# A change to a kernel

A Trainium2 kernel in raw Bass. Each change is traced through the code before it is run; then its result is given, and at the end why.

## The inputs

From the reference program:

~~~python
kernel_name = 'mk_macaron_d2_jaxref_r8_0cad33'
~~~

The reference program's inputs, by name, type and shape:

~~~text
L0_attn_x: float32 [4, 256, 512]
L0_attn_wq: float32 [512, 512]
L0_attn_wk: float32 [512, 128]
L0_attn_wv: float32 [512, 128]
L0_attn_wo: float32 [512, 512]
L0_ffn_gate_w: float32 [8, 512]
L0_ffn_base_w: float32 [512, 512]
L0_ffn_base_b: float32 [512]
L0_ffn_lora_A: float32 [8, 16, 512]
L0_ffn_lora_B: float32 [8, 512, 16]
L1_attn_in_proj_w: float32 [18560, 512]
L1_attn_conv_w: float32 [10240, 1, 4]
L1_attn_conv_b: float32 [10240]
L1_attn_dt_bias: float32 [128]
L1_attn_D: float32 [128]
L1_attn_norm_w: float32 [8192]
L1_attn_out_proj_w: float32 [512, 8192]
L1_ffn_W_gate: float32 [1376, 512]
L1_ffn_W_up: float32 [1376, 512]
L1_ffn_W_down: float32 [512, 1376]
~~~

## The kernel

This version passes the check below. Parts that the changes do not touch are left out, as marked.

~~~python
from contextlib import ExitStack
import numpy as np
import concourse.bass as bass
from concourse import mybir
ALU = mybir.AluOpType
ACT = mybir.ActivationFunctionType
F32 = mybir.dt.float32
F32R = mybir.dt.float32r
BF16 = mybir.dt.bfloat16
AX = mybir.AxisListType
P = 128
B, S, D = 4, 256, 512
KC = D // P
NT = B * S // P
EPS = 1e-5
# ... lines 16 to 18 left out
NH, NKV, HD = 32, 8, 16
NQKV = (NH + 2 * NKV) * HD
F = 1376
NF = -(-F // P)
MH, MP, NG, NST = 128, 64, 8, 128
INTER = MH * MP
TPG = INTER // NG // P
GROUP = INTER // NG
SLOTA, SLOTB = 6, 4
C_ID, C_MASK, C_NEG, C_A, C_IOTA, C_COS, C_SIN = 0, 128, 512, 640, 768, 776, 808
C_POW = 840
C_LOW = 848
C_END = 976
# ... lines 32 to 35 left out
def build(nc, x_in, w0_in, b0_in, lb_in, wqkv_in, wo_in, fa_in, fb_in, ma_in, mb_in, dtw_in, chp_in, cst_in, out):
    ctx = ExitStack()
    top = [-(-nc.sbuf_base // 64) * 64]
    def place(name, shape, dt, at=None):
        size = int(np.prod(shape[1:])) * (2 if dt == BF16 else 4)
        where = top[0] if at is None else at
        t = nc.alloc_sbuf_tensor_at(name, shape, dt, offset=where)
        if at is None:
            top[0] += -(-size // 32) * 32
        assert where + size <= nc.sbuf_usable_end, name
        return t
    x = place("x", [P, NT, D], F32)
    xTh = place("xTh", [P, KC, NT * P], F32R)
    xTl = place("xTl", [P, KC, NT * P], F32R)
    cst = place("cst", [P, C_END], F32)
    chp = place("chp", [P, CP_END], F32)
    work = place("work", [P, 2, D], F32)
# ... lines 53 to 58 stand in the diff
    slotB_at = top[0]
    wBh = place("wBh", [P, SLOTB, 512], F32R)
    wBl = place("wBl", [P, SLOTB, 512], F32R)
    rawA = place("rawA", [P, SLOTA, 512], F32, slotA_at + SLOTA * 512 * 4)
    rawB = place("rawB", [P, SLOTB, 512], F32, slotB_at + SLOTB * 512 * 4)
# ... lines 64 to 123 left out
    oacc = place("oacc", [P, NT, D], F32)
# ... lines 125 to 139 left out
    yTh = place("yTh", [P, 2, NT * P], F32R)
    yTl = place("yTl", [P, 2, NT * P], F32R)
    sq = place("sq", [P, NT * P], F32)
    sqt = place("sqt", [P, 512], F32)
    ss = place("ss", [P, NT], F32)
    rstd = place("rstd", [P, NT], F32)
# ... lines 146 to 148 left out
    ps = ctx.enter_context(nc.psum_tensor("ps", [P, 8, 512], F32))
# ... lines 150 to 152 left out
    ones = cst[:, C_MASK + P:C_MASK + P + 1]
    low = cst[:, C_LOW:C_LOW + P]
    def sem(name):
        return ctx.enter_context(nc.semaphore(name))
# ... lines 157 to 165 left out
    x_new = sem("x_tile_updated")
    ln_var, ln_rstd, ln_norm, ln_tp, ln_hi, ln_lo = (
        sem(n) for n in ("ln_variance", "ln_rstd", "ln_normalized", "ln_transposed", "ln_hi", "ln_lo"))
# ... lines 169 to 173 left out
        sem(n) for n in ("a_projected", "a_v_ready", "a_rope_ready", "a_qk_transposed", "a_qT_ready", "a_kT_ready"))
    a_qh, a_ql, a_kh, a_kl, a_pt2 = (
        sem(n) for n in ("a_q_hi", "a_q_lo", "a_k_hi", "a_k_lo", "a_probsT_second_ready"))
    a_s, a_nm, a_exp, a_rc, a_p, a_tr, a_pt, a_pv, a_ohi, a_olo, a_o = (
        sem(n) for n in ("a_scores", "a_negmax", "a_exp", "a_recip", "a_probs", "a_probs_transposed", "a_probsT_ready",
                         "a_pv", "a_out_hi", "a_out_lo", "a_out_projected"))
    rawA_s = [sem(f"rawA_loaded{i}") for i in range(SLOTA)]
    rawB_s = [sem(f"rawB_loaded{i}") for i in range(SLOTB)]
    A_hi, A_lo, B_hi, B_lo = (sem(n) for n in ("wA_hi", "wA_lo", "wB_hi", "wB_lo"))
    f_gu, f_g, f_h, f_hh, f_hl = (
        sem(n) for n in ("f_gate_up", "f_silu", "f_hidden", "f_hidden_hi", "f_hidden_lo"))
    m_dtp, m_dts, m_dtd, m_dtt, m_dA, m_cst, m_csf, m_end, m_u, m_wdt, m_erow, m_ctt, m_ctok, m_scr = (
        sem(n) for n in ("m_dt_product", "m_dt_act", "m_dt_ready", "m_dt_transposed", "m_dA", "m_cumsum", "m_cs_ready",
                         "m_to_chunk_end", "m_chunk_end_decay", "m_end_weights", "m_start_decay", "m_cs_transposed",
                         "m_cs_tokens", "m_scratch_written"))
    m_dttok = sem("m_dt_tokens")
    m_in, m_acc, m_tap, m_conv, m_gate = (
        sem(n) for n in ("m_in_product", "m_conv_start", "m_conv_taps", "m_conv_silu", "m_gate_silu"))
    m_cb, m_cbm, m_exp, m_s, m_tr, m_xdt = (
        sem(n) for n in ("m_cb_product", "m_cb_masked", "m_exp", "m_s", "m_x_transposed", "m_xdt"))
    m_rows = [sem(f"m_rows_loaded{i}") for i in range(2)]
    m_y, m_yx, m_yg, m_yhi, m_ylo, m_sq, m_ss, m_out, m_osum = (
        sem(n) for n in ("m_y", "m_y_skip", "m_y_gated", "m_y_hi", "m_y_lo", "m_sq", "m_sumsq", "m_out_product",
                         "m_out_summed"))
    m_sqt = sem("m_square")
# ... lines 199 to 204 stand in the diff
    A0M = 2 * 2 * NF
    A0G = A0M + 1
    NA_G = 2 + 2 * TPG
    A0F = A0G + NG * NA_G
    B0G = 2 * NF
    B0F = B0G + NG * TPG
    GCH = 2 * NA_G
    XCH = 4 + 2 * TPG
    OB = 2 * NF
    DN = [0, OB + NT * NG * TPG // 2]
    FREE = 2
# ... lines 216 to 221 stand in the diff
        return (k, t) if t < NT else (k + 1, t - NT)
    def ln_steps(i, k):
        steps = {1 + j: (k, AHEAD + j) for j in range(NT - AHEAD)}
        if i == 0:
            steps.update({NF + 2 + j: (k + 1, j) for j in range(AHEAD)})
        return steps
    block = ctx.enter_context(nc.Block())
    def next_step(v, g):
        return (v + 1, g) if v < TPG - 1 else (0, g + 1)
# ... lines 231 to 243 left out
    def _(sp):
# ... lines 245 to 265 left out
        def load_B(n, src, g=0, per=0):
# ... lines 267 to 269 left out
            elif m >= B0G or per:
                sp.wait_ge(m_out, g * (NT * per // 2) + OB + NT * ((m - B0G) // 2 + 1))
            elif m >= 0:
                sp.wait_ge(m_out, m + 1)
# ... lines 274 to 285 left out
        def mamba_B(i, g):
            src = mb_in[g * TPG + i] if isinstance(g, int) else mb_in[bass.ds(g * TPG + i, 1)].squeeze(0)
            load_B(B0G + i, src, g, TPG)
        def mamba_rows(v, g):
            k = g * TPG + v
            if not (isinstance(k, int) and k < 2):
                sp.wait_ge(m_y, 2 * (k - 1) + FREE)
            h = slice(2 * k, 2 * k + 2) if isinstance(k, int) else bass.ds(2 * k, 2)
            sp.dma_start(eb[:, v % 2, :, :, :], scr[h].partition_broadcast(P)).then_inc(m_rows[v % 2], 16)
# ... lines 295 to 302 stand in the diff
        swiglu_loads(0, 0, True)
        load_A(A0M, dtw_in)
        for i in range(6):
            mamba_A(i, 0)
# ... lines 307 to 312 left out
        sp.wait_ge(m_scr, 32)
        mamba_rows(0, 0)
        step(0, 0)
        for g in range(NG - 1):
# ... lines 317 to 323 stand in the diff
        for t in range(NT):
            sp.wait_ge(x_new, XB[5] + NT + t + 1)
            sp.dma_start(ot[:, t, :], x[:, t, :]).then_inc(out_s, 16)
        sp.wait_ge(out_s, 16 * NT)
    @block.gpsimd
    def _(pool):
        nc.gpsimd.memset(vv[:, :, :, :], 0.0).then_inc(pads, 1)
        def layer_rstd(k, t):
            pool.wait_ge(ln_var, 8 * k + t + 1)
            s = t % 2
            nc.gpsimd.tensor_tensor(brs[:, s:s + 1], brs[:, s:s + 1], cst[:, C_POW:C_POW + 1],
                                    ALU.pow).then_inc(ln_rstd, 1)
# ... lines 336 to 343 left out
        nc.gpsimd.tensor_scalar(bh[:, :], bh[:, :], 0.5, None, ALU.mult).then_inc(const_b, 1)
        pool.wait_ge(const_b, 1)
        def bias(i, k):
# ... lines 347 to 388 left out
        for n in range(16 * B):
# ... lines 390 to 398 left out
            nc.gpsimd.tensor_tensor(sl, sl, r, ALU.mult).then_inc(a_p, 1)
            if b + 1 < B and 3 <= s < 7:
                key_lo(b + 1, s - 3)
        def lo_A(n, g=0, per=0):
            pool.wait_ge(A_hi, g * per + n + 1)
            slot = n % SLOTA
            nc.gpsimd.tensor_tensor(wAl[:, slot, :], rawA[:, slot, :], wAh[:, slot, :].bitcast(F32),
                                    ALU.subtract).then_inc(A_lo, 1)
        def lo_B(n, g=0, per=0):
            pool.wait_ge(B_hi, g * per + n + 1)
            slot = n % SLOTB
            nc.gpsimd.tensor_tensor(wBl[:, slot, :], rawB[:, slot, :], wBh[:, slot, :].bitcast(F32),
                                    ALU.subtract).then_inc(B_lo, 1)
        for t in range(3):
            layer_rstd(2, t)
# ... lines 414 to 422 stand in the diff
                if s + 2 < 2 * NF or i == 0:
                    lo_A(a0 + 2 * (s + 2))
                    lo_A(a0 + 2 * (s + 2) + 1)
                if s + 1 < 2 * NF:
                    lo_B(b0 + s + 1)
                if s == NF and i == 0:
                    layer_rstd(k + 1, 0)
                    layer_rstd(k + 1, 1)
# ... lines 431 to 441 left out
        def square(v, g, p):
            pool.wait_ge(m_yg, 2 * (g * TPG + v) + p + 1 + FREE)
            half = slice(512 * p, 512 * p + 512)
            y = gt[:, v % 2, half]
            if v == 0:
                pool.wait_ge(m_ss, g + FREE)
                nc.gpsimd.tensor_tensor(sq[:, half], y, y, ALU.mult).then_inc(m_sq, 1)
            else:
                k = g * 2 * (TPG - 1) + 2 * (v - 1) + p + 1
                pool.wait_ge(m_sq, 2 * (g * TPG + v) + p + FREE)
                nc.gpsimd.tensor_tensor(sqt[:, :], y, y, ALU.mult).then_inc(m_sqt, 1)
                pool.wait_ge(m_sqt, k)
                nc.gpsimd.tensor_tensor(sq[:, half], sq[:, half], sqt[:, :], ALU.add).then_inc(m_sq, 1)
        def rstd_of(g):
            pool.wait_ge(m_var, g + 1 + FREE)
            nc.gpsimd.tensor_tensor(rstd[:, :], ss[:, :], cst[:, C_POW:C_POW + NT],
                                    ALU.pow).then_inc(m_rstd, 1)
# ... lines 459 to 475 stand in the diff
        pool.sem_inc(m_rstd, FREE)
        step(0, 0, first=True)
        step(1, 0)
        for g in range(NG - 1):
            for v in range(2, TPG):
# ... lines 481 to 489 stand in the diff
        def layer_hi(k, t, bank):
            act.wait_ge(ln_tp, 8 * k + t + 1)
            nc.scalar.activation(xTh[:, :, t * P:(t + 1) * P], ps[:, bank, :].rearrange("p (k t) -> p k t", k=KC),
                                 ACT.Copy).then_inc(ln_hi, 1)
# ... lines 494 to 502 left out
        for j in range(4):
            nc.scalar.activation(negb[:, j, :], cst[:, C_NEG:C_NEG + P], ACT.Copy).then_inc(act_step, 1)
        def hi_A(n, g=0, per=0):
            act.wait_ge(rawA_s[n % SLOTA], g * (16 * per // SLOTA) + after_slot_fill(n, SLOTA))
            nc.scalar.activation(wAh[:, n % SLOTA, :], rawA[:, n % SLOTA, :], ACT.Copy).then_inc(A_hi, 1)
        def hi_B(n, g=0, per=0):
            act.wait_ge(rawB_s[n % SLOTB], g * (16 * per // SLOTB) + after_slot_fill(n, SLOTB))
            nc.scalar.activation(wBh[:, n % SLOTB, :], rawB[:, n % SLOTB, :], ACT.Copy).then_inc(B_hi, 1)
        def experts(i, k):
            for t in range(-1, NT + AHEAD - 1):
# ... lines 513 to 520 left out
                if 0 <= t < NT:
                    act.wait_ge(l0_max, 8 * i + t + 1)
                    nc.scalar.activation(e2[:, t % 2, :], v8[:, t % 2, 0:1], ACT.Exp, bias=v8[:, t % 2, 1:2],
                                         scale=-1.0).then_inc(l0_exp, 1)
# ... lines 525 to 567 left out
        for n in range(N + LAG + 2):
# ... lines 569 to 583 left out
            if n < 16 * B:
# ... lines 585 to 592 left out
                for j in range(4):
                    nc.scalar.activation(probs(n)[:, 0:nk, j, :],
                                         ps[:, bank:bank + nk, j * P:(j + 1) * P], ACT.Exp,
                                         bias=nm[:, n % 2, j:j + 1], scale=HD ** -0.5,
                                         accum_out=sm[:, n % RS, j:j + 1]).then_inc(a_exp, 1)
                if b + 1 < B and 3 <= s < 7:
                    key_hi(b + 1, s - 3)
# ... lines 600 to 608 stand in the diff
                    hi_A(a0 + 2 * (s + 2))
                    hi_A(a0 + 2 * (s + 2) + 1)
                if s + 1 < 2 * NF:
                    hi_B(b0 + s + 1)
# ... lines 613 to 619 left out
                if s >= 2:
                    act.wait_ge(m_out, DN[i] + s - 1)
# ... lines 622 to 657 left out
        def conv_start(g, c, slot):
# ... lines 659 to 663 left out
            nc.scalar.activation(work[:, k % 2, :], ps[:, c % 3, :], ACT.Identity, bias=param(slot, c // 2, 4),
                                 scale=param(slot, c // 2, 3)).then_inc(m_acc, 1)
        def conv_silu(g, c):
            k = conv_index(0, c)
            tile, half = c // 2, slice(512 * (c % 2), 512 * (c % 2) + 512)
# ... lines 669 to 687 left out
        def spans(v, g, p):
            k = g * TPG + v
            act.wait_ge(m_rows[v % 2], 16 * (g * (TPG // 2) + v // 2 + 1))
            for h in range(2):
                for t in range(4 * p, 4 * p + 4):
                    start = gc1[:, t, h:h + 1] if v == 0 else gc0[:, t, 2 * v + h:2 * v + h + 1]
                    last = nc.scalar.activation(eb[:, v % 2, h, t, :], eb[:, v % 2, h, t, :], ACT.Relu, bias=start,
                                                scale=-1.0)
            last.then_inc(m_neg, 1)
        def decay_exp(v, g, p):
            act.wait_ge(m_neg, 2 * (g * TPG + v) + p + 1)
            e = eb[:, v % 2, :, 4 * p:4 * p + 4, :].rearrange("p h t q -> p h (t q)")
            nc.scalar.activation(e, e, ACT.Exp, scale=-1.0).then_inc(m_exp, 1)
        def y_hi(g, v, p):
            k = g * TPG + v
            act.wait_ge(m_yg, 2 * k + p + 1 + FREE)
            act.wait_ge(m_out, g * (NT * TPG // 2) + OB + NT * (v // 2) - 4 + 4 * p)
            half = slice(512 * p, 512 * p + 512)
            nc.scalar.activation(yTh[:, v % 2, half], gt[:, v % 2, half], ACT.Copy,
                                 scale=param(0, 2 + 2 * v, 6)).then_inc(m_yhi, 1)
        def step(v, g, last=False, first=False):
            gn, todo = step_chunks(v, g, last)
            conv = [c for c in todo if c < 4 or (c // 2) % 2 == 0]
            gate = [c for c in todo if c not in conv]
            slot = 0
            tiles = step_tiles(v, last)
            if v == 0:
                act.wait_ge(m_yhi, 2 * g * TPG + FREE)
            for i in tiles[:len(tiles) // 2]:
                hi_A(A0G + i, g, NA_G)
            if v == 0:
# ... lines 719 to 736 stand in the diff
            conv_start(gn, conv[1], slot)
            for i in tiles[len(tiles) // 2:]:
                hi_A(A0G + i, g, NA_G)
            if len(conv) > 2:
                conv_silu(gn, conv[0])
                conv_start(gn, conv[2], slot)
                conv_silu(gn, conv[1])
# ... lines 744 to 753 left out
            else:
# ... lines 755 to 757 left out
                y_hi(g, v, 0)
            gate_silu(gn, gate[0])
            if len(conv) == 2:
                y_hi(g, v, 1)
            gate_silu(gn, gate[1])
            decay_exp(*vn, 0)
            decay_exp(*vn, 1)
# ... lines 765 to 770 stand in the diff
        conv_start(0, 1, 1)
        for a in range(2):
            act.wait_ge(m_dtt, a + 1)
            nc.scalar.activation(dtt[:, 4 * a:4 * a + 4, :], ps[:, 6 + a, :].rearrange("p (t h) -> p t h", t=4),
# ... lines 775 to 808 left out
        act.sem_inc(m_yhi, FREE)
        step(0, 0, first=True)
        step(1, 0, first=True)
        for g in range(NG - 1):
            for v in range(2, TPG):
# ... lines 814 to 821 stand in the diff
        count = [0]
        def link(ins):
            count[0] += 1
            ins.then_inc(dve_step, 1)
            dve.wait_ge(dve_step, count[0])
        def layer_stats(k, t):
            s = t % 2
            if k == 0:
                dve.wait_ge(x_in_s[t], 16)
            else:
                dve.wait_ge(x_new, XB[k] + t + 1)
            link(nc.vector.bn_stats(bst[:, s, :], x[:, t, :]))
            link(nc.vector.bn_aggr(bmv[:, s, :], bst[:, s, :]))
            nc.vector.tensor_scalar(brs[:, s:s + 1], bmv[:, s, 1:2], EPS, None, ALU.add).then_inc(ln_var, 1)
        def layer_norm(k, t):
            s = t % 2
            dve.wait_ge(ln_rstd, 8 * k + t + 1)
            if 8 * k + t >= 2:
                dve.wait_ge(ln_tp, 8 * k + t - 1)
            nc.vector.tensor_scalar(work[:, s, :], x[:, t, :], bmv[:, s, 0:1], brs[:, s:s + 1],
                                    ALU.subtract, ALU.mult).then_inc(ln_norm, 1)
        def layer_lo(k, t, bank):
            dve.wait_ge(ln_hi, 8 * k + t + 1)
            cols = slice(t * P, (t + 1) * P)
            nc.vector.tensor_tensor(xTl[:, :, cols], ps[:, bank, :].rearrange("p (k t) -> p k t", k=KC),
                                    xTh[:, :, cols].bitcast(F32), ALU.subtract).then_inc(ln_lo, 1)
        def layer(k, first, end, bank, update=None):
            for t in range(first, end + 2):
                if update and t < NT:
                    update(t)
                if t < NT:
                    layer_stats(k, t)
                if first <= t - 1 < NT:
                    layer_norm(k, t - 1)
                if t - 2 >= first:
                    layer_lo(k, t - 2, bank + t % 2)
# ... lines 858 to 943 left out
        def attention():
# ... lines 945 to 962 left out
            for n in range(N + LAG + 4):
# ... lines 964 to 993 left out
                if n >= LAG + 4 and (n - LAG - 4) % 8 == 7:
                    t = (n - LAG - 4) // 8
                    dve.wait_ge(a_o, t + 1)
                    nc.vector.tensor_tensor(x[:, t, :], ps[:, 0, :], x[:, t, :], ALU.add).then_inc(x_new, 1)
        attention()
# ... lines 999 to 1014 stand in the diff
                    dve.wait_ge(f_hl, n - 1)
                nc.vector.tensor_tensor(hs[:, n % 2, :], ps[:, 2 * (n % 2) + 1, :], gs[:, n % 2, :],
                                        ALU.mult).then_inc(f_h, 1)
                if s in steps:
                    layer_lo(*steps[s], 2 - 2 * (n % 2))
# ... lines 1020 to 1032 left out
                if s % NF == NF - 1:
                    dve.wait_ge(m_out, DN[i] + s + 1)
# ... lines 1035 to 1058 left out
        def taps(g, c, which=(1, 2, 3)):
            n, k = conv_index(g, c), conv_index(0, c)
            acc = work[:, k % 2, :].rearrange("p (b l) -> p b l", b=2)
            src = ps[:, c % 3, :].rearrange("p (b l) -> p b l", b=2)
            for j in which:
                if j == 1:
                    dve.wait_ge(m_acc, n + 1)
                else:
                    dve.wait_ge(m_tap, 3 * n + j - 1)
                nc.vector.scalar_tensor_tensor(out=acc[:, :, j:S], in0=src[:, :, 0:S - j],
                                               scalar=param(g, c // 2, 3 - j), in1=acc[:, :, j:S],
                                               op0=ALU.mult, op1=ALU.add).then_inc(m_tap, 1)
# ... lines 1071 to 1076 left out
        def scale_x(v, g, p):
            k = g * TPG + v
            dve.wait_ge(m_tr, 2 * k + p + 1)
            h = slice(2 * k, 2 * k + 2) if isinstance(g, int) else bass.ds(2 * k, 2)
            src = ps[:, TBANK[p], :].rearrange("p (t h d) -> p t h d", t=4, h=2)
            nc.vector.tensor_tensor(xdt[:, 4 * p:4 * p + 4, :].rearrange("p t (h d) -> p t h d", h=2), src,
                                    dtt[:, 4 * p:4 * p + 4, h].unsqueeze(3).to_broadcast([P, 4, 2, MP]), ALU.mult)
            nc.vector.tensor_tensor(xo[:, 2 * p:2 * p + 2, :].rearrange("p t (h d) -> p t h d", h=2), src[:, 0:4:2],
                                    wdt[:, 2 * p:2 * p + 2, h].unsqueeze(3).to_broadcast([P, 2, 2, MP]),
                                    ALU.mult).then_inc(m_xdt, 1)
        def decay_off(v, g, p):
            k = g * TPG + v
            dve.wait_ge(m_rows[v % 2], 16 * (g * (TPG // 2) + v // 2 + 1))
            if v == 0:
                dve.wait_ge(m_cbm, B * (g + 1))
            e = eb[:, v % 2, :, NT + 2 * p:NT + 2 * p + 2, :].rearrange("p h t q -> p h (t q)")
            w = cbO[:, 2 * p:2 * p + 2, :].rearrange("p t q -> p (t q)")
            nc.vector.tensor_tensor(e, e, w.unsqueeze(1).to_broadcast([P, 2, 2 * P]), ALU.mult)
        def decay(v, g, p):
            dve.wait_ge(m_exp, 2 * (g * TPG + v) + p + 1)
            e = eb[:, v % 2, :, 4 * p:4 * p + 4, :].rearrange("p h t q -> p h (t q)")
            w = cbD[:, 4 * p:4 * p + 4, :].rearrange("p t q -> p (t q)")
            nc.vector.tensor_tensor(e, e, w.unsqueeze(1).to_broadcast([P, 2, 4 * P]), ALU.mult).then_inc(m_s, 1)
        def skip(g, v, p):
            k = 2 * (g * TPG + v) + p
            half = slice(512 * p, 512 * p + 512)
            dve.wait_ge(m_y, k + 1 + FREE)
            nc.vector.scalar_tensor_tensor(out=xc[:, v % 2, half], in0=xc[:, v % 2, half],
                                           scalar=param(g, 2 + 2 * v, 5), in1=ps[:, YBANK[p], :], op0=ALU.mult,
                                           op1=ALU.add).then_inc(m_yx, 1)
        def gate(g, v, p):
            k = 2 * (g * TPG + v) + p
            half = slice(512 * p, 512 * p + 512)
            dve.wait_ge(m_yx, k + 1 + FREE)
            dve.wait_ge(m_gate, k + 1)
            nc.vector.tensor_tensor(gt[:, v % 2, half], xc[:, v % 2, half], gt[:, v % 2, half],
                                    ALU.mult).then_inc(m_yg, 1)
        def y_lo(g, v, p):
            half = slice(512 * p, 512 * p + 512)
            dve.wait_ge(m_yhi, 2 * (g * TPG + v) + p + 1 + FREE)
            nc.vector.scalar_tensor_tensor(out=yTl[:, v % 2, half], in0=gt[:, v % 2, half],
                                           scalar=param(g, 2 + 2 * v, 6), in1=yTh[:, v % 2, half].bitcast(F32),
                                           op0=ALU.mult, op1=ALU.subtract).then_inc(m_ylo, 1)
        def update(g, t):
            if t % 4 == 0:
                dve.wait_ge(m_rstd, g + 1 + FREE)
            dve.wait_ge(m_osum, 32 * g + 24 + t + 1 + FREE)
            nc.vector.scalar_tensor_tensor(out=x[:, t, :], in0=oacc[:, t, :], scalar=rstd[:, t:t + 1],
                                           in1=x[:, t, :], op0=ALU.mult, op1=ALU.add).then_inc(x_new, 1)
        def evacuate(v, g, t):
            j = v // 2
            done = 8 * j + t + 1
            dve.wait_ge(m_out, g * (NT * TPG // 2) + OB + done)
            if j == 0:
                if not (isinstance(g, int) and g == 0):
                    update(g - 1, t)
                    dve.wait_ge(x_new, g * NT + XB[4] + t + 1)
                nc.vector.tensor_copy(oacc[:, t, :], ps[:, OBANK[t % 3], :]).then_inc(m_osum, 1)
            else:
                dve.wait_ge(m_osum, 32 * g + done - 8 + FREE)
                nc.vector.tensor_tensor(oacc[:, t, :], ps[:, OBANK[t % 3], :], oacc[:, t, :],
                                        ALU.add).then_inc(m_osum, 1)
        def mean_square(g, bank):
# ... lines 1140 to 1157 stand in the diff
                if v == 0:
                    mean_square(g - 1, 4)
            skip(g, v, 0)
            gate(g, v, 0)
            skip(g, v, 1)
            gate(g, v, 1)
            if len(conv) > 2:
                taps(gn, conv[2])
            y_lo(g, v, 0)
            if len(conv) > 2:
                taps(gn, conv[3])
            y_lo(g, v, 1)
            if len(conv) > 2:
                taps(gn, conv[4])
# ... lines 1172 to 1191 stand in the diff
        nc.vector.tensor_tensor(dA[:, :, :], dtt[:, :, :],
                                cst[:, C_A:C_A + MH].unsqueeze(1).to_broadcast([P, NT, MH]),
                                ALU.mult).then_inc(m_dA, 1)
        dve.wait_ge(m_u, 1)
        nc.vector.tensor_tensor(wdt[:, :, :], wdt[:, :, :], dtt[:, 0:NT:2, :], ALU.mult).then_inc(m_wdt, 1)
        for c in range(2, 6):
            taps(0, c)
        for b in range(B):
            mask_cb(0, b)
        dve.sem_inc(m_yg, FREE)
        dve.sem_inc(m_ylo, FREE)
        dve.sem_inc(m_yx, FREE)
        dve.sem_inc(m_osum, FREE)
# ... lines 1205 to 1209 left out
        decay(0, 0, 0)
        decay(0, 0, 1)
        step(0, 0, first=True)
        step(1, 0)
        step(2, 0)
        for g in range(NG - 1):
            for v in range(3, TPG):
# ... lines 1217 to 1224 stand in the diff
        def mm(o, l, r, start, end, **kw):
            return nc.tensor.matmul(o, l, r, start=start, stop=end, **kw)
        def product(o, lh, ll, rh, rl, start=True, end=True, **kw):
            passes = [(a, b) for l, r in ((lh, rh), (lh, rl), (ll, rh)) for a, b in zip(l, r)]
            for n, (a, b) in enumerate(passes):
                last = mm(o, a, b, start and n == 0, end and n == len(passes) - 1, **kw)
            return last
        def layer_transpose(k, t, bank, single):
            pe.wait_ge(ln_norm, 8 * k + t + 1)
            need = 8 * k + t + (0 if single else -1)
            if need >= 1:
                pe.wait_ge(ln_lo, need)
            for kc in range(KC):
                last = nc.tensor.transpose(ps[:, bank, kc * P:(kc + 1) * P], work[:, t % 2, kc * P:(kc + 1) * P], ident)
            last.then_inc(ln_tp, 1)
        def xT(t):
            cols = slice(t * P, (t + 1) * P)
# ... lines 1242 to 1286 left out
        def attention():
# ... lines 1288 to 1321 left out
            for n in range(N + LAG + 3):
# ... lines 1323 to 1340 left out
                if n >= LAG + 1 and (n - LAG - 1) % 4 == 3 and n - LAG - 1 < N:
# ... lines 1342 to 1349 left out
                    for q, (kc, par) in enumerate(terms):
                        for j in range(4):
                            cols = slice(HD, 3 * HD) if par == 0 else slice(0, 2 * HD)
# ... lines 1353 to 1369 left out
                if n >= LAG + 3 and (n - LAG - 3) % 8 == 7:
                    t = (n - LAG - 3) // 8
                    pe.wait_ge(a_olo, 2 * t + 2)
                    if t >= 1:
                        pe.wait_ge(x_new, XB[2] + t)
# ... lines 1375 to 1379 left out
        def wA(n):
            s = n % SLOTA
            v = [w[:, s, :].rearrange("p (k c) -> p k c", k=KC) for w in (wAh, wAl)]
            return [v[0][:, kc, :] for kc in range(KC)], [v[1][:, kc, :] for kc in range(KC)]
# ... lines 1384 to 1392 stand in the diff
                    half = s // NF
                    if s % NF == 0:
                        pe.wait_ge(ln_lo, 8 * k + 4 + 4 * half)
# ... lines 1396 to 1400 left out
                    for u in range(2):
# ... lines 1402 to 1404 left out
                        cols = slice(512 * half, 512 * half + 512)
# ... lines 1406 to 1411 left out
                if s >= 1:
                    m = s - 1
                    nb = b0 + m
# ... lines 1415 to 1419 left out
                    for q in range(4):
                        cols = slice(q * P, (q + 1) * P)
# ... lines 1422 to 1426 left out
        def in_chunk(g, c):
            tile, half = c // 2, c % 2
# ... lines 1429 to 1442 left out
            cols = slice(512 * half, 512 * half + 512)
            return product(ps[:, c % 3, :], wh, wl, [xTh[:, kc, cols] for kc in range(KC)],
                           [xTl[:, kc, cols] for kc in range(KC)])
        def chunk(g, c):
            in_chunk(g, c).then_inc(m_in, 1)
# ... lines 1448 to 1458 left out
        def transposes(v, g, p):
            k = g * TPG + v
            pe.wait_ge(m_conv, g * XCH + 4 + 2 * v + p + 1)
            if not (isinstance(k, int) and k == 0):
                pe.wait_ge(m_yx, 2 * k + p - 1 + FREE)
            for t in range(4):
                cols = slice((4 * p + t) * P, (4 * p + t + 1) * P)
                last = nc.tensor.transpose(ps[:, TBANK[p], t * P:(t + 1) * P], xc[:, v % 2, cols], ident)
            last.then_inc(m_tr, 1)
        def y_products(v, g, p):
# ... lines 1469 to 1471 left out
            pe.wait_ge(m_yx, 2 * k + p - 1 + FREE)
            halves = [(h, slice(MP * h, MP * h + MP)) for h in range(2)]
            for q in range(2):
                b = 2 * p + q
                first, second = slice(q * S, q * S + P), slice(q * S + P, q * S + S)
                for h, rows in halves:
                    mm(ps[rows, YBANK[p], first], xdt[:, 2 * b, rows], eb[:, v % 2, h, 2 * b, :], True, True,
                       tile_position=(0, MP * h))
                for h, rows in halves:
                    mm(ps[rows, YBANK[p], second], xdt[:, 2 * b + 1, rows], eb[:, v % 2, h, 2 * b + 1, :], True, False,
                       tile_position=(0, MP * h))
                for h, rows in halves:
# ... lines 1484 to 1490 stand in the diff
                pe.wait_ge(B_lo, B0G + g * TPG + v + 1)
            pe.wait_ge(m_ylo, 2 * k + half + 1 + FREE)
            for t in range(4 * half, 4 * half + 4):
                if t == 0:
                    pe.wait_ge(m_osum, 32 * g + 8 * j - 1 + FREE)
                elif t in (1, 2):
# ... lines 1497 to 1503 stand in the diff
                cols = slice(t * P, (t + 1) * P)
                last = product(ps[:, OBANK[t % 3], :], [yTh[:, q, cols] for q in range(2)],
                               [yTl[:, q, cols] for q in range(2)], [wBh[:, q, :] for q in nb],
                               [wBl[:, q, :] for q in nb])
                last.then_inc(m_out, 1)
        def sum_squares(g, bank):
            pe.wait_ge(m_sq, 2 * TPG * (g + 1) + FREE)
            pe.wait_ge(m_osum, 32 * g + 24 + 6 + FREE)
            for t in range(NT):
                last = mm(ps[:, bank, t:t + 1], sq[:, t * P:(t + 1) * P], ones, True, True)
# ... lines 1514 to 1523 stand in the diff
                if v == 0:
                    sum_squares(gp, 4)
            y_products(v, g, 0)
# ... lines 1527 to 1546 stand in the diff
        pe.wait_ge(x_new, XB[4] + NT)
        wh, wl = wA(A0M)
        for half in range(2):
            if half:
                for t in range(AHEAD, NT):
                    layer_transpose(4, t, 3 + t % 2, False)
                pe.wait_ge(ln_lo, 40)
            cols = slice(512 * half, 512 * half + 512)
# ... lines 1555 to 1560 left out
        for a in range(2):
            for t in range(4):
                cols = slice((4 * a + t) * P, (4 * a + t + 1) * P)
# ... lines 1564 to 1571 left out
        mm(ps[:, 3, :].rearrange("p (b h) -> p b h", b=B), low, dA[:, 0:NT:2, :], True, True).then_inc(m_end, 1)
# ... lines 1573 to 1585 left out
        pe.sem_inc(m_y, FREE)
        pe.sem_inc(m_ss, FREE)
        transposes(0, 0, 0)
        transposes(0, 0, 1)
        step(0, 0, first=True)
        for g in range(NG - 1):
# ... lines 1592 to 1599 stand in the diff
    c = np.zeros((P, C_END), np.float32)
    i = np.arange(P)
    upper = (i[:, None] <= i[None, :]).astype(np.float32)
    c[:, C_ID:C_ID + P] = np.eye(P, dtype=np.float32)
# ... lines 1604 to 1619 left out
def kernel(**inputs):
# ... lines 1621 to 1643 left out
    tiles = INTER // P
# ... lines 1645 to 1654 left out
    conv = _np.concatenate([cw, cbias], 2)
# ... lines 1656 to 1674 left out
~~~

## The check

Each version is built for the chip and then run in the instruction-level simulator with its race detector on. The run must end, and the outputs must be finite and agree with the reference within bounds. A version can fail by a data race, a semaphore race, a deadlock, NaN or inf, wrong values, a read of memory that it has not written, or a refusal by the build. The simulator fills memory that was never written with NaN and refuses most reads of bytes that still belong to an earlier tile.

## Change 1, to the kernel above

~~~diff
--- before.py
+++ after.py
@@ -53,6 +53,7 @@
     bst = place("bst", [P, 2, 6], F32)
     bmv = place("bmv", [P, 2, 2], F32)
     brs = place("brs", [P, 2], F32)
+    bsh = place("bsh", [P, 2], F32)
     slotA_at = top[0]
     wAh = place("wAh", [P, SLOTA, 512], F32R)
     wAl = place("wAl", [P, SLOTA, 512], F32R)
@@ -199,6 +200,7 @@
     m_neg = sem("m_decay_exponent")
     m_rstd = sem("m_rstd")
     m_var = sem("m_mean_square")
+    ln_shift = sem("ln_shift")
     m_par = sem("m_params")
     out_s = sem("out_stored")
     XB = [0, 0, 8, 16, 24, 24 + NT * NG]
@@ -216,6 +218,8 @@
     OBANK = (7, 3, 4)
     YBANK = (5, 6)
     TBANK = YBANK
+    FBANK = (7, 4, 3, 0, 1, 7, 4, 3)
+    SBANK = (5, 2)
     CBANK = (3, 4)
     AHEAD = 4
     def ln_tile(k, t):
@@ -295,8 +299,7 @@
         def step(v, g, last=False):
             for i in step_tiles(v, last):
                 mamba_A(i, g)
-            if not (last and v == TPG - 1):
-                mamba_rows(*next_step(v, g))
+            mamba_rows(*next_step(v, g))
             if v % 2 == 0 and not (last and v == TPG - 2):
                 mamba_B(v + 2, g)
                 mamba_B(v + 3, g)
@@ -317,7 +320,7 @@
             for v in range(1, TPG):
                 step(v, g)
             step(0, g + 1)
-        for v in range(1, TPG):
+        for v in range(1, TPG - 1):
             step(v, NG - 1, last=True)
         swiglu_loads(A0F, B0F, False)
         ot = out.rearrange("b (c p) d -> p (b c) d", p=P)
@@ -414,9 +417,6 @@
         bias(1, 2)
         def swiglu(i, k, a0, b0):
             steps = ln_steps(i, k)
-            if i == 1:
-                for t in range(AHEAD):
-                    layer_rstd(k, t)
             layer_rstd(k, AHEAD)
             layer_rstd(k, AHEAD + 1)
             for s in range(2 * NF):
@@ -459,17 +459,28 @@
         def step(v, g, last=False, first=False):
             for i in step_tiles(v, last):
                 lo_A(A0G + i, g, NA_G)
-            if v % 2 == 1 and not (last and v == TPG - 1):
+            if v % 2 == 1:
                 lo_B(B0G + v + 1, g, TPG)
                 lo_B(B0G + v + 2, g, TPG)
-            if last and v == TPG - 1:
-                for u in range(4):
-                    lo_A(A0F + u)
-                lo_B(B0F)
             if v == 0 and not first:
                 rstd_of(g - 1)
             square(v, g, 0)
             square(v, g, 1)
+        def last_rstd(p):
+            pool.wait_ge(m_var, NG + p + FREE)
+            tiles = slice(4 * p, 4 * p + 4)
+            nc.gpsimd.tensor_tensor(rstd[:, tiles], ss[:, tiles], cst[:, C_POW:C_POW + 4],
+                                    ALU.pow).then_inc(m_rstd, 1)
+        def finish():
+            for u in range(4):
+                lo_A(A0F + u)
+            lo_B(B0F)
+            square(TPG - 1, NG - 1, 0)
+            last_rstd(0)
+            square(TPG - 1, NG - 1, 1)
+            for t in range(AHEAD):
+                layer_rstd(5, t)
+            last_rstd(1)
         lo_A(A0G + 5)
         pool.sem_inc(m_sq, FREE)
         pool.sem_inc(m_var, FREE)
@@ -481,9 +492,9 @@
                 step(v, g)
             step(0, g + 1)
             step(1, g + 1)
-        for v in range(2, TPG):
+        for v in range(2, TPG - 1):
             step(v, NG - 1, last=True)
-        rstd_of(NG - 1)
+        finish()
         swiglu(1, 5, A0F, B0F)
     @block.scalar
     def _(act):
@@ -600,9 +611,6 @@
         experts(1, 2)
         def swiglu(i, k, a0, b0):
             steps = ln_steps(i, k)
-            if i == 1:
-                for t in range(AHEAD):
-                    layer_hi(k, t, t % 2)
             for s in range(2 * NF):
                 n = 2 * NF * i + s
                 if s + 2 < 2 * NF or i == 0:
@@ -719,18 +727,11 @@
                 fetch_params(0, g)
                 fetch_starts(gc0, g, 2 * TPG)
                 act.wait_ge(m_par, 6 * (g + 1) + 3)
-            elif v == TPG - 1 and not last:
+            elif v == TPG - 1:
                 slot = 1
                 fetch_params(1, g + 1)
                 fetch_starts(gc1, g + 1, 2)
                 act.wait_ge(m_par, 6 * (g + 1) + 6)
-            if last and v == TPG - 1:
-                for u in range(4):
-                    hi_A(A0F + u)
-                hi_B(B0F)
-                y_hi(g, v, 0)
-                y_hi(g, v, 1)
-                return
             vn = next_step(v, g)
             conv_start(gn, conv[0], slot)
             spans(*vn, 0)
@@ -765,6 +766,24 @@
             if v % 2 == 1:
                 hi_B(B0G + v + 1, g, TPG)
                 hi_B(B0G + v + 2, g, TPG)
+        def last_norm(t):
+            a = t % 2
+            act.wait_ge(ln_shift, t + 1)
+            if t >= 2:
+                act.wait_ge(ln_tp, 8 * 5 + t - 1)
+            nc.scalar.activation(work[:, a, :], x[:, t, :], ACT.Identity, bias=bsh[:, a:a + 1],
+                                 scale=brs[:, a:a + 1]).then_inc(ln_norm, 1)
+        def finish():
+            for u in range(4):
+                hi_A(A0F + u)
+            hi_B(B0F)
+            y_hi(NG - 1, TPG - 1, 0)
+            y_hi(NG - 1, TPG - 1, 1)
+            last_norm(0)
+            for t in range(1, AHEAD):
+                last_norm(t)
+                layer_hi(5, t - 1, YBANK[(t - 1) % 2])
+            layer_hi(5, AHEAD - 1, YBANK[(AHEAD - 1) % 2])
         fetch_params(1, 0)
         act.wait_ge(m_par, 2)
         conv_start(0, 0, 1)
@@ -814,8 +833,9 @@
                 step(v, g)
             step(0, g + 1)
             step(1, g + 1)
-        for v in range(2, TPG):
+        for v in range(2, TPG - 1):
             step(v, NG - 1, last=True)
+        finish()
         swiglu(1, 5, A0F, B0F)
     @block.vector
     def _(dve):
@@ -999,16 +1019,15 @@
         experts(1, 2)
         def swiglu(i, k):
             steps = ln_steps(i, k)
-            if i == 1:
-                layer(k, 0, AHEAD, 0, lambda t: update(NG - 1, t))
-                for t in range(AHEAD + 2, NT):
-                    update(NG - 1, t)
-            else:
+            if i == 0:
                 layer_stats(k, AHEAD)
                 layer_norm(k, AHEAD)
                 layer_stats(k, AHEAD + 1)
             for s in range(2 * NF):
                 n = 2 * NF * i + s
+                if i == 1 and s == 1:
+                    for t in range(AHEAD + 2, NT):
+                        update(NG - 1, t)
                 dve.wait_ge(f_g, n + 1)
                 dve.wait_ge(f_gu, 2 * n + 2)
                 if n >= 2:
@@ -1140,18 +1159,66 @@
             dve.wait_ge(m_ss, g + 1 + FREE)
             nc.vector.tensor_scalar(ss[:, :], ps[:, bank, 0:NT], 1.0 / GROUP, EPS, ALU.mult,
                                     ALU.add).then_inc(m_var, 1)
+        def last_mean_square(p):
+            dve.wait_ge(m_ss, NG + p + FREE)
+            nc.vector.tensor_scalar(ss[:, 4 * p:4 * p + 4], ps[:, SBANK[p], 0:4], 1.0 / GROUP, EPS, ALU.mult,
+                                    ALU.add).then_inc(m_var, 1)
+        def last_evacuate(t):
+            done = 24 + t + 1
+            dve.wait_ge(m_out, (NG - 1) * (NT * TPG // 2) + OB + done)
+            dve.wait_ge(m_osum, 32 * (NG - 1) + done - 8 + FREE)
+            nc.vector.tensor_tensor(oacc[:, t, :], ps[:, FBANK[t], :], oacc[:, t, :], ALU.add).then_inc(m_osum, 1)
+        def shift(t):
+            a = t % 2
+            dve.wait_ge(ln_rstd, 8 * 5 + t + 1)
+            if t >= 2:
+                dve.wait_ge(ln_norm, 8 * 5 + t - 1)
+            nc.vector.tensor_scalar(bsh[:, a:a + 1], bmv[:, a, 0:1], brs[:, a:a + 1], -1.0, ALU.mult,
+                                    ALU.mult).then_inc(ln_shift, 1)
+        def finish():
+            g, v = NG - 1, TPG - 1
+            skip(g, v, 0)
+            gate(g, v, 0)
+            skip(g, v, 1)
+            gate(g, v, 1)
+            y_lo(g, v, 0)
+            y_lo(g, v, 1)
+            last_mean_square(0)
+            for t in range(AHEAD):
+                last_evacuate(t)
+                update(g, t)
+                if t >= 1:
+                    shift(t - 1)
+                if t >= 2:
+                    dve.wait_ge(ln_norm, 8 * 5 + t - 1)
+                layer_stats(5, t)
+                if t >= 2:
+                    layer_lo(5, t - 2, YBANK[t % 2])
+            last_evacuate(4)
+            shift(3)
+            layer_lo(5, 2, YBANK[0])
+            last_evacuate(5)
+            last_mean_square(1)
+            layer_lo(5, 3, YBANK[1])
+            last_evacuate(6)
+            last_evacuate(7)
+            dve.wait_ge(ln_norm, 8 * 5 + AHEAD)
+            dve.wait_ge(m_rstd, NG + 1 + FREE)
+            update(g, 4)
+            layer_stats(5, 4)
+            update(g, 5)
+            layer_stats(5, 5)
+            layer_norm(5, 4)
         def step(v, g, last=False, first=False):
             gn, todo = step_chunks(v, g, last)
             conv = [c for c in todo if c < 4 or (c // 2) % 2 == 0]
-            more = not (last and v == TPG - 1)
             drain = v % 2 == 0 and not first
             before = (v - 1, g) if v else (TPG - 1, g - 1)
-            if more:
-                taps(gn, conv[0])
-                taps(gn, conv[1], (1,))
-                if drain:
-                    evacuate(*before, 4)
-                taps(gn, conv[1], (2, 3))
+            taps(gn, conv[0])
+            taps(gn, conv[1], (1,))
+            if drain:
+                evacuate(*before, 4)
+            taps(gn, conv[1], (2, 3))
             if drain:
                 for t in range(5, NT):
                     evacuate(*before, t)
@@ -1172,20 +1239,16 @@
                 taps(gn, conv[5])
                 for b in range(B):
                     mask_cb(gn, b)
-            if more:
-                vn = next_step(v, g)
-                decay_off(*vn, 0)
-                decay_off(*vn, 1)
-                scale_x(*vn, 0)
-                scale_x(*vn, 1)
+            vn = next_step(v, g)
+            decay_off(*vn, 0)
+            decay_off(*vn, 1)
+            scale_x(*vn, 0)
+            scale_x(*vn, 1)
             if v % 2 == 1:
-                for t in range(4 if more else NT):
+                for t in range(4):
                     evacuate(v, g, t)
-            if more:
-                decay(*vn, 0)
-                decay(*vn, 1)
-            else:
-                mean_square(g, 5)
+            decay(*vn, 0)
+            decay(*vn, 1)
         taps(0, 0)
         taps(0, 1)
         dve.wait_ge(m_dttok, 2)
@@ -1217,8 +1280,9 @@
                 step(v, g)
             for v in range(3):
                 step(v, g + 1)
-        for v in range(3, TPG):
+        for v in range(3, TPG - 1):
             step(v, NG - 1, last=True)
+        finish()
         swiglu(1, 5)
     @block.tensor
     def _(pe):
@@ -1384,9 +1448,10 @@
         def swiglu(i, k, a0, b0):
             steps = ln_steps(i, k)
             if i == 1:
-                for t in range(AHEAD):
-                    layer_transpose(k, t, t % 2, False)
-            pe.wait_ge(x_new, XB[k] + NT)
+                pe.wait_ge(m_osum, 32 * NG + FREE)
+                pe.wait_ge(m_var, NG + 1 + FREE)
+            else:
+                pe.wait_ge(x_new, XB[k] + NT)
             for s in range(2 * NF + 1):
                 n = 2 * NF * i + s
                 if s < 2 * NF:
@@ -1484,7 +1549,7 @@
                     last = mm(ps[rows, YBANK[p], second], xo[:, b, rows], eb[:, v % 2, h, NT + b, :], False, True,
                               tile_position=(0, MP * h))
             last.then_inc(m_y, 1)
-        def out_products(v, g, half, end=False):
+        def out_products(v, g, half):
             k, j = g * TPG + v, v // 2
             nb = [(B0G + v - 1) % SLOTB, (B0G + v) % SLOTB]
             if half == 0:
@@ -1497,7 +1562,7 @@
                     pe.wait_ge(m_osum, 32 * g + 8 * j + FREE)
                     if v == 1 and t == 2:
                         pe.wait_ge(m_var, g + FREE)
-                    if v == TPG - 1 and not end:
+                    if v == TPG - 1:
                         pe.wait_ge(m_cbm, B * (g + 2))
                 else:
                     pe.wait_ge(m_osum, 32 * g + 8 * j + t - 2 + FREE)
@@ -1514,10 +1579,8 @@
             last.then_inc(m_ss, 1)
         def step(v, g, last=False, first=False):
             gn, todo = step_chunks(v, g, last)
-            more = not (last and v == TPG - 1)
-            if more:
-                chunk(gn, todo[0])
-                chunk(gn, todo[1])
+            chunk(gn, todo[0])
+            chunk(gn, todo[1])
             if v % 2 == 0 and not first:
                 vp, gp = (v - 1, g) if v else (TPG - 1, g - 1)
                 out_products(vp, gp, 1)
@@ -1527,20 +1590,61 @@
             y_products(v, g, 1)
             for c in todo[2:7]:
                 chunk(gn, c)
-            if v == TPG - 1 and more:
+            if v == TPG - 1:
                 bc(gn, 0)
                 bc(gn, 1)
                 chunk(gn, todo[7])
                 bc(gn, 2)
                 bc(gn, 3)
-            if more:
-                transposes(*next_step(v, g), 0)
-                transposes(*next_step(v, g), 1)
+            transposes(*next_step(v, g), 0)
+            transposes(*next_step(v, g), 1)
             if v % 2 == 1:
-                out_products(v, g, 0, not more)
-            if not more:
-                out_products(v, g, 1)
-                sum_squares(g, 5)
+                out_products(v, g, 0)
+        def last_out(t, vs):
+            cols = slice(t * P, (t + 1) * P)
+            nb = [(B0G + v) % SLOTB for v in vs]
+            return product(ps[:, FBANK[t], :], [yTh[:, v % 2, cols] for v in vs], [yTl[:, v % 2, cols] for v in vs],
+                           [wBh[:, q, :] for q in nb], [wBl[:, q, :] for q in nb], vs[0] == TPG - 2, vs[-1] == TPG - 1)
+        def last_squares(p):
+            pe.wait_ge(m_sq, 2 * TPG * NG - 1 + p + FREE)
+            if p == 0:
+                pe.wait_ge(m_yx, 2 * TPG * NG - 1 + FREE)
+            else:
+                pe.wait_ge(m_gate, 2 * TPG * NG)
+            for t in range(4):
+                last = mm(ps[:, SBANK[p], t:t + 1], sq[:, (4 * p + t) * P:(4 * p + t + 1) * P], ones, True, True)
+            last.then_inc(m_ss, 1)
+        def finish():
+            g, v = NG - 1, TPG - 1
+            k, osum = g * TPG + v, 32 * (NG - 1) + 24 + FREE
+            pe.wait_ge(B_lo, B0G + k)
+            pe.wait_ge(m_ylo, 2 * k - 1 + FREE)
+            pe.wait_ge(m_osum, osum)
+            for t in range(3):
+                last_out(t, (v - 1,))
+            pe.wait_ge(m_tap, 3 * NG * XCH)
+            last_out(3, (v - 1,))
+            y_products(v, g, 0)
+            y_products(v, g, 1)
+            pe.wait_ge(m_ylo, 2 * k + FREE)
+            pe.wait_ge(m_gate, 2 * k + 1)
+            last_out(4, (v - 1,))
+            last_squares(0)
+            pe.wait_ge(B_lo, B0G + k + 1)
+            pe.wait_ge(m_ylo, 2 * k + 1 + FREE)
+            for t in range(4):
+                last_out(t, (v,)).then_inc(m_out, 1)
+            pe.wait_ge(m_ylo, 2 * k + 2 + FREE)
+            last_out(4, (v,)).then_inc(m_out, 1)
+            pe.wait_ge(m_var, NG + FREE)
+            layer_transpose(5, 0, YBANK[0], False)
+            last_squares(1)
+            for t in range(5, NT):
+                pe.wait_ge(m_osum, osum + t - 4)
+                last_out(t, (v - 1, v)).then_inc(m_out, 1)
+                if t == 5:
+                    pe.wait_ge(m_yx, 2 * TPG * NG + FREE)
+                layer_transpose(5, t - 4, YBANK[(t - 4) % 2], False)
         pe.wait_ge(A_lo, A0M + 1)
         pe.wait_ge(ln_lo, 8 * 4 + AHEAD)
         chunk(0, 0)
@@ -1592,8 +1696,9 @@
             for v in range(1, TPG):
                 step(v, g)
             step(0, g + 1)
-        for v in range(1, TPG):
+        for v in range(1, TPG - 1):
             step(v, NG - 1, last=True)
+        finish()
         swiglu(1, 5, A0F, B0F)
     ctx.close()
 def constants():
~~~

### Trace

1. Hunks in order.
 - New [P,2] buffer `bsh` and semaphore `ln_shift`.
 - `FBANK = (7,4,3,0,1,7,4,3)`, `SBANK = (5,2)`.
 - sp: loops end at v=6, rows always fetched.
 - Pool: `last_rstd`, `finish`; layer-5 rstds for tiles 0..3 leave swiglu.
 - ACT: `last_norm`, `finish`; the layer-5 `layer_hi` calls move there.
 - DVE: split mean square, `last_evacuate`, `shift`, `finish`; updates 6 and 7 go to s==1 of swiglu.
 - PE: `last_out`, `last_squares`, `finish`; the `x_new` wait for i==1 becomes `m_osum` and `m_var` waits.

2. Constants: TPG=8, NG=8, NF=11, XCH=20, OB=22, B0G=22, FREE=2, NT=8. XB[5]=88.

3. Does dropping step 7 lose a load or conversion? The old ACT step returned for last v=7 after only the first half of `tiles`, so a correct old version had no tiles there. Rows for (7,7) come from sp step 6. B tiles v=6 and 7 come from step 4, and their hi/lo parts from step 5. `spans`, `decay_exp`, `scale_x` and `decay` for (7,7) run in step 6 through `next_step`. Nothing is dropped.

4. PE start of finish: k=63, `osum`=250. `m_osum` 250 means 24 evacuations of group 7. The last of them, (5,7,t=4..7), are in DVE step 6, fed by PE step 6. Banks 7, 4, 3 are then free. `B_lo` 22+63 covers v=6; `m_ylo` 127 is half 0 of v=6 (2·62+1+2), and 128 is half 1, waited before t=4.

5. Banks 0, 1, 2. A group has 36 chunks. Chunks 32 and 33 (conv tile 16) use banks 2 and 0; 34 and 35 (gate tile 17) use 1 and 2. Bank 0 is taken after `m_tap` 3·8·20=480, all taps. Bank 1 is taken after `m_gate` 127, the first of v=7. Bank 2 is taken after `m_gate` 128. Each last reader is covered.

6. Do open accumulations survive? t=0..4 start in banks 7,4,3,0,1 with start true, end false. In between, PE writes only banks 5 and 6. The Trainium skill's PSUM page says a starting matmul clears bits of its own bank and quadrants only. The v=7 calls have `vs[0] == TPG - 2` false, so they add. t=5..7 do both at once, in banks 7,4,3, after `m_osum` 251, 252, 253, which are evacuations 0, 1, 2 of those banks. Weight slots: (22+6)%4=0, (22+7)%4=1; B0F=86 goes to slot 2, whose load waits for `m_out` 22+248. No weight is overwritten early.

7. Bank 5: `y_products`, then `skip` reads, `m_yx` 129 (skip half 0), then sums, DVE reads, `m_var` 10, then transpose 0. Bank 6: transpose 1 after `m_yx` 130. Transposes 2 and 3 wait `ln_lo` 41 and 42 through `need = 8 * k + t - 1`. Hi and lo use the same `YBANK[t%2]`. Closed.

8. Counts: `m_sq` waits 129 and 130 match squares of (7,7). `m_ss` 10 and 11: FREE 2, seven groups, then two halves. `m_var` likewise. `m_rstd` 10 admits updates 0..3, and update 4 follows the explicit wait for 11. The halves of `ss` and `rstd` are disjoint.

9. Layer-5 norm. `shift(t)` needs `ln_rstd` 41+t and writes -mean·rstd; ACT gives x·rstd + shift, which is the same norm. Both are legal [P,1] operands. Reuse of `bsh[a]`: `ln_norm` 40+t-1 says last_norm(t-2) ended. Reuse of `brs[a]` by stats(t) has the same wait. `bmv[a]` was read by shift(t-2), which the same wait covers, since last_norm(t-2) waited for that shift. `work[a]` for t=2,3 waits `ln_tp` 41, 42; for t=0,1 its last reader, `conv_silu`, is covered through the `ln_shift` wait. Could two engines' increments of `ln_norm` mix? ACT starts after `ln_shift` from DVE, and DVE's layer_norm(5,4) follows `ln_norm` 44. They are ordered.

10. Can the engines block each other? PE transpose 0 needs shift(0), which needs evacuation 1; `m_out` for t=0..4 is already issued. DVE at t=2 needs ln_hi 41; ACT runs last_norm(1) (shift 1 done just before), then hi(0). DVE at t=3 needs ln_hi 42: ACT last_norm(2) has shift(2), and PE transpose 1 follows last_squares(1) and last_out(5), with osum+1 met. PE transpose 3 needs last_norm(3), which needs shift(3), after evacuation 4, already fed. DVE lo(2) needs transpose 2, free by ln_lo 41. Then evacuation 5, mean square 1, lo(3), evacuations 6 and 7 all have issued producers. Pool does rstds 0..3 before last_rstd(1), and DVE's need for them comes first. Pool's early `lo_B(B0F)` needs only pair (4,5) finished. No cycle.

11. `x_new`: layer 5 tile t waits 88+t+1. The counts are 8+8+8+8+56 before group 7, so update(7,t) gives 88+t+1. Good.

12. swiglu i==1 on PE: `m_osum` 258 frees 7,4,3,0,1; `m_var` 11 frees bank 2; `ln_lo` 44 at s=0 covers banks 5 and 6. DVE enters with stats 0..5, norms 0..4, lo 0..3, as before. Updates 6 and 7 come at the top of s==1. Would stats(5,6) be asked for in s=0? `ln_steps` starts at step 1 with tile 4's lo; the norm and stats lines are left out. Placing them at s=1 with tile 4 fits the old state, so the printed lines show no wait in s=0. Whether a swiglu buffer shares `oacc`'s bytes is also left out.

13. xTh overwrite by layer_hi(5,0) follows `ln_tp` from PE, after every group-7 chunk. yTh slot 1 is rewritten after `m_out` 22+224+20 and +24, v=5's reads. `bsh` costs 32 bytes; the limit cannot be formed here.

14. Weighing: no fault found. The riskiest new accesses are the open sums in banks 0 and 1, closed by `pe.wait_ge(m_tap, 3 * NG * XCH)` and `pe.wait_ge(m_gate, 2 * k + 1)`. The remaining risk is the deferred updates beside unprinted swiglu lines. The forecast is a pass.

Verdict before the run: it passes the check (chance of passing: 79 in 100).

### Result

The version passed the check. It also gave the right result on a Trainium2 chip.

## Why change 1 passed

A near version failed with a data race:

~~~text
RaceCondition: Single-core race (core 0)
WRITE(rstd_132) without proper synchronization with prior op READ(rstd_132) which is DVE instruction #2598, but this WRITE is only synchronized with DVE instructions through #2594.
[cut]
~~~

From that version to this one:

~~~diff
--- before.py
+++ after.py
@@ -1204,4 +1204,5 @@
             last_evacuate(7)
             dve.wait_ge(ln_norm, 8 * 5 + AHEAD)
+            dve.wait_ge(m_rstd, NG + 1 + FREE)
             update(g, 4)
             layer_stats(5, 4)
~~~

The easiest place to break was the second half of `rstd`. Before the change, one `rstd_of(NG - 1)` wrote all eight columns and raised `m_rstd` to 10, so the wait in `update`, `g + 1 + FREE` = 7+1+2 = 10, covered every tile. Now `last_rstd(0)` writes columns 0..3 and gives 10, while `last_rstd(1)` writes columns 4..7 and gives 11. Yet `update(g, 4)` still asks only for 10 by itself. The line that keeps it right is `dve.wait_ge(m_rstd, NG + 1 + FREE)`, which is 8+1+2 = 11, placed before `update(g, 4)`; updates 5, 6 and 7 follow it on DVE.

The near version lacks just that line. Its wait `ln_norm` 44 proves that Pool's four `layer_rstd(5, t)` ran, but `last_rstd(1)` comes after them. The message has a WRITE of `rstd` unordered with DVE read #2598, the write being ordered only through #2594. The read is likely `update(g, 4)`, the write likely `last_rstd(1)`, and #2594 likely `last_mean_square(1)`, whose `m_var` increment Pool waits for.

The deciding rule comes from the code's counts, and the message confirms it: a consumer must wait for the count that its own half's producer gives, or for a later signal that covers it. The near version on a chip: not run.

The trace in hindsight. The forecast was right. Step 8 decided it: `m_rstd` 10 admits updates 0..3 and "update 4 follows the explicit wait for 11", which is the line the near version lacks. The final step named the open sums in banks 0 and 1 as riskiest instead; their waits recount to 480 and 127 and also hold. Step 12 rested on left-out swiglu lines for the deferred updates 6 and 7, and step 3 inferred the tile split from the old early return. The pass settles both doubts for this run.

To carry over. When one producer of a buffer is split into halves that each raise the same semaphore, recount every consumer's wait: a helper that waits for the old single count covers only the first half.
